# A change to a kernel

A Trainium2 kernel in Tile for eight cores. Each change is traced through the code before it is run; then its result is given, and at the end why.

## The inputs

From the reference program:

~~~python
kernel_name = 'mk_xattn_ffn_d2_seqx_r8_1f18a5'
~~~

The reference program's inputs, by name, type and shape, before any split over the cores:

~~~text
x: bfloat16 [8, 128, 128]
ctx_768: bfloat16 [8, 128, 96]
L0_xattn_Wq: bfloat16 [128, 128]
L0_xattn_bq: bfloat16 [128]
L0_xattn_Wkv: bfloat16 [256, 96]
L0_xattn_bkv: bfloat16 [256]
L0_xattn_Wo: bfloat16 [128, 128]
L0_xattn_bo: bfloat16 [128]
L0_ffn_router_w: bfloat16 [8, 128]
L0_ffn_expert_fc: bfloat16 [8, 128, 512]
L0_ffn_expert_proj: bfloat16 [8, 128, 512]
L1_xattn_Wq: bfloat16 [128, 128]
L1_xattn_bq: bfloat16 [128]
L1_xattn_Wk: bfloat16 [96, 128]
L1_xattn_bk: bfloat16 [128]
L1_xattn_Wv: bfloat16 [96, 128]
L1_xattn_bv: bfloat16 [128]
L1_xattn_Wo: bfloat16 [128, 128]
L1_xattn_bo: bfloat16 [128]
L1_ffn_Wg: bfloat16 [128, 8]
L1_ffn_bg: bfloat16 [8]
L1_ffn_W1: bfloat16 [8, 128, 256]
L1_ffn_b1: bfloat16 [8, 256]
L1_ffn_W2: bfloat16 [8, 256, 128]
L1_ffn_b2: bfloat16 [8, 128]
~~~

## The kernel

This version passes the check below.

~~~python
import math
import concourse.tile as tile
from concourse import bass, mybir
BF = mybir.dt.bfloat16
F32 = mybir.dt.float32
U32 = mybir.dt.uint32
I32 = mybir.dt.int32
ALU = mybir.AluOpType
ACT = mybir.ActivationFunctionType
AX = mybir.AxisListType
ENG = mybir.EngineType
SCALE = 1.0 / math.sqrt(8.0)
CLAMP = 10000.0
THRESH = 4096
Z_MIN, Z_MAX = 1e-20, 1e25
def input_shard_spec():
    b = ("core_a", "core_b", "hbm")
    return {"x": (b, None, None), "ctx_768": (b, None, None)}
def kernel(tc, ins, outs):
    nc = tc.nc
    out = outs[0]
    pe, dve, act, pool = nc.tensor, nc.vector, nc.scalar, nc.gpsimd
    mm = pe.matmul
    with (
        tc.sbuf_pool(name="sb", bufs=1) as sb,
        tc.sbuf_pool(name="wk", bufs=2) as wk,
        tc.psum_pool(name="pbig", bufs=4) as pbig,
        tc.psum_pool(name="psm", bufs=2) as psm,
        tc.psum_pool(name="pacc", bufs=2) as pacc,
        tc.manual_schedule(engines={ENG.PE, ENG.DVE, ENG.Activation, ENG.Pool, ENG.SP}),
    ):
        def T(shape, dt, name):
            return sb.tile(shape, dt, name=name)
        def small(shape, dt, name):
            return psm.tile(shape, dt, name=name, tag="small")
        def bank(shape, name):
            return pbig.tile(shape, F32, name=name, tag="big")
        ident = T([128, 128], BF, "ident")
        ones = T([128, 512], BF, "ones")
        eps = T([128, 1], F32, "eps")
        iota8 = T([128, 8], F32, "iota8")
        v1 = [T([128, 16, 9], BF, f"v1_{i}") for i in range(2)]
        wkp = [T([97, 4, 136], BF, f"wkp{i}") for i in range(2)]
        bkv = T([97, 256], BF, "bkv")
        wv0 = T([97, 16, 8], BF, "wv0")
        ctxT = T([97, 128], BF, "ctxT")
        e8 = T([8, 8, 128], BF, "e8")
        xs = T([128, 128], BF, "xs")
        ctx = T([128, 96], BF, "ctx")
        wkv = T([128, 2, 96], BF, "wkv")
        wq0 = T([128, 128], BF, "wq0")
        wo0 = T([128, 128], BF, "wo0")
        rw = T([8, 128], BF, "rw")
        fc = T([128, 8, 512], BF, "fc")
        proj = T([128, 8, 512], BF, "proj")
        wq1 = T([128, 128], BF, "wq1")
        wk1 = T([97, 128], BF, "wk1")
        wv1 = T([97, 128], BF, "wv1")
        wo1 = T([128, 128], BF, "wo1")
        wg = T([128, 8], BF, "wg")
        w1 = T([128, 8, 256], BF, "w1")
        w2 = T([128, 8, 2, 128], BF, "w2")
        b1 = T([8, 256], BF, "b1")
        row = T([1, 2048 + 64], BF, "row")
        ROW = {}
        off = 0
        for n, w in (("L0_xattn_bq", 128), ("L0_xattn_bo", 128),
                     ("L1_xattn_bq", 128), ("L1_xattn_bo", 128), ("L1_ffn_bg", 8), ("L1_ffn_b2", 1024)):
            ROW[n] = row[0:1, off:off + w]
            off += w
        def ldrow(n, dst=None):
            src = ins[n][:] if len(ins[n].shape) == 1 else ins[n][:].flatten()
            nc.sync.dma_start(out=ROW[n] if dst is None else dst, in_=src.unsqueeze(0))
        nc.sync.dma_start(out=xs[:], in_=ins["x"][0])
        act.dma_start(out=ctx[:], in_=ins["ctx_768"][0])
        nc.sync.dma_start(out=wkv[:], in_=ins["L0_xattn_Wkv"].rearrange("(a p) c -> p a c", p=128))
        nc.sync.dma_start(out=wq0[:], in_=ins["L0_xattn_Wq"][:, :])
        ldrow("L0_xattn_bkv", bkv[96:97, :])
        act.preload_act_table_set("natural_log_exp_and_others")
        ldrow("L0_xattn_bq")
        nc.sync.dma_start(out=wo0[:], in_=ins["L0_xattn_Wo"][:, :])
        ldrow("L0_xattn_bo")
        nc.sync.dma_start(out=rw[:], in_=ins["L0_ffn_router_w"][:, :])
        nc.sync.dma_start(out=wk1[0:96, :], in_=ins["L1_xattn_Wk"][:, :])
        ldrow("L1_xattn_bk", wk1[96:97, :])
        nc.sync.dma_start(out=wv1[0:96, :], in_=ins["L1_xattn_Wv"][:, :])
        ldrow("L1_xattn_bv", wv1[96:97, :])
        nc.sync.dma_start(out=wq1[:], in_=ins["L1_xattn_Wq"][:, :])
        ldrow("L1_xattn_bq")
        ldrow("L1_xattn_bo")
        nc.sync.dma_start(out=wo1[:], in_=ins["L1_xattn_Wo"][:, :])
        nc.sync.dma_start(out=wg[:], in_=ins["L1_ffn_Wg"][:, :])
        ldrow("L1_ffn_bg")
        nc.sync.dma_start(out=b1[:], in_=ins["L1_ffn_b1"][:, :])
        ldrow("L1_ffn_b2")
        dve.memset(ones[:, 0:128], 1.0)
        pool.memset(ident[:], 1.0)
        pool.affine_select(out=ident[:], in_=ident[:], compare_op=ALU.is_equal, fill=0.0, base=0,
                           pattern=[[-1, 128]], channel_multiplier=1)
        dve.memset(eps[:], 1e-5)
        dve.memset(wkp[0][:], 0.0)
        dve.memset(ctxT[96:97, :], 1.0)
        for i in range(2):
            dve.memset(v1[i][:, :, 8:9], 1.0)
        pool.memset(wkp[1][:], 0.0)
        pool.memset(ones[:, 128:512], 1.0)
        for e in range(0, 8, 2):
            pool.dma_start(out=proj[:, e:e + 2], in_=ins["L0_ffn_expert_proj"][e:e + 2].rearrange("e d h -> d e h"))
        for e in range(0, 8, 2):
            pool.dma_start(out=fc[:, e:e + 2], in_=ins["L0_ffn_expert_fc"][e:e + 2].rearrange("e d h -> d e h"))
        def lhs_pad(t, v):
            f = t.rearrange("c v k -> c (v k)")
            return f[:, 128 * v:128 * v + 128]
        fast = [True]
        spare = [None]
        def warm(n):
            if fast[0] and n > 0:
                if spare[0] is None:
                    spare[0] = pacc.tile([128, 512], F32, name="acc", tag="acc")
                for _ in range(n):
                    mm(spare[0][:, 0:128], lhsT=ones[:, 0:128], rhs=ones[:, 0:128], start=True, stop=True)
        def take():
            t = spare[0]
            spare[0] = None
            return pacc.tile([128, 512], F32, name="acc", tag="acc") if t is None else t
        def transpose_ps(src, rows, cols, name="tp"):
            ps = small([cols, rows], BF, name)
            pe.transpose(ps[:], src, ident[:rows, :rows])
            return ps
        def copy(eng, out_, in_):
            if eng is act:
                act.copy(out=out_, in_=in_)
            else:
                eng.tensor_copy(out=out_, in_=in_)
        def transpose(src, rows, cols, name, eng=dve):
            ps = transpose_ps(src, rows, cols)
            dst = T([cols, rows], BF, name)
            copy(eng, dst[:], ps[:])
            return dst
        def stats(src):
            st = wk.tile([128, 6], F32, name="st", tag="st")
            dve.bn_stats(out=st[:], in_=src)
            mv = wk.tile([128, 2], F32, name="mv", tag="mv")
            dve.bn_aggr(out=mv[:], in_=st[:])
            lg = wk.tile([128, 1], F32, name="lg", tag="lg")
            act.activation(lg[:], mv[:, 1:2], ACT.Ln, bias=eps[:])
            rs = wk.tile([128, 1], F32, name="rs", tag="rs")
            act.activation(rs[:], lg[:], ACT.Exp, scale=-0.5)
            return mv, rs
        def normal(src, mv, rs, name):
            xn = T([128, 128], BF, "xn" + name)
            dve.tensor_scalar(out=xn[:], in0=src, scalar1=mv[:, 0:1], scalar2=rs[:], op0=ALU.subtract, op1=ALU.mult)
            return xn
        def normalize(src, mv, rs, name):
            return transpose(normal(src, mv, rs, name)[:], 128, 128, "xT" + name)
        def keys(i):
            kps = bank([128, 4, 128], "kps")
            for v in range(4):
                mm(kps[:, v], lhsT=lhs_pad(wkp[i][:], v), rhs=ctxT[:], start=True, stop=True)
            k = T([128, 4, 128], BF, f"kexp{i}")
            act.copy(out=k[:].rearrange("r v m -> r (v m)"), in_=kps[:].rearrange("r v m -> r (v m)"))
            return k
        def values(i, w, eng):
            vps = small([128, 16, 8], F32, "vps")
            mm(vps[:], lhsT=ctxT[:], rhs=w, start=True, stop=True)
            copy(eng, v1[i][:, :, 0:8], vps[:])
        warm(21)
        mv, rs = stats(xs[:])
        copy(dve, ctxT[0:96, :], transpose_ps(ctx[:], 128, 96)[:])
        warm(3)
        ps = small([96, 2, 128], BF, "tp2")
        for a in range(2):
            pe.transpose(ps[:, a], wkv[:, a], ident[:])
        wkvh = ps[:].rearrange("c a (h k j) -> c (a h) k j", h=8, k=2)
        bkvh = bkv[96:97, :].rearrange("o (h k j) -> o h k j", h=16, k=2)
        def pad_dst(t):
            return t.rearrange("c v (q k) -> c v q k", k=8)[:, :, 0:16:4, :]
        act.copy(out=pad_dst(wkp[0][0:96]), in_=wkvh[:, :, 0, :].rearrange("c (p v) j -> c v p j", v=4))
        act.copy(out=wv0[0:96], in_=wkvh[:, :, 1, :])
        xn = normal(xs[:], mv, rs, "0")
        dve.tensor_copy(out=pad_dst(wkp[0][96:97]), in_=bkvh[:, :, 0, :].rearrange("o (p v) j -> o v p j", v=4))
        warm(1)
        wq0T = transpose(wq0[:], 128, 128, "wq0T")
        xT = transpose(xn[:], 128, 128, "xT0")
        dve.tensor_copy(out=wv0[96:97], in_=bkvh[:, :, 1, :])
        kexp0 = keys(0)
        tasks = []
        def bg(n=1):
            for _ in range(min(n, len(tasks))):
                for f in tasks.pop(0):
                    f()
        projT = T([128, 8, 4, 128], BF, "projT")
        def proj_task(e, eng):
            t = []
            def f():
                t.append(small([128, 4, 128], BF, "tpp"))
                for c in range(4):
                    pe.transpose(t[0][:, c], proj[:, e, c * 128:(c + 1) * 128], ident[:])
            def g():
                copy(eng, projT[:, e].rearrange("h c d -> h (c d)"), t[0][:].rearrange("h c d -> h (c d)"))
            return f, g
        recs = T([128, 2, 16], F32, "recs")
        def query(xT, wqT, bq):
            qps = small([128, 128], F32, "qps")
            mm(qps[:], lhsT=bq, rhs=ones[0:1, 0:128], start=True, stop=False)
            mm(qps[:], lhsT=wqT, rhs=xT[:], start=False, stop=True)
            q = wk.tile([128, 128], BF, name="q", tag="q")
            dve.tensor_copy(out=q[:], in_=qps[:])
            return q
        def mix(O, rec):
            dve.reciprocal(out=rec, in_=O[:, :, 8])
            On = wk.tile([128, 16, 8], BF, name="On", tag="On")
            dve.tensor_tensor(out=On[:], in0=O[:, :, 0:8], in1=rec.unsqueeze(2).to_broadcast([128, 16, 8]), op=ALU.mult)
            return On
        def attention(i, q, kexp, v, hook, fill):
            O = take()[:, 0:144].rearrange("q (h j) -> q h j", j=9)
            S = []
            for p in range(4):
                S.append(bank([128, 4, 128], "S"))
                r = slice(32 * p, 32 * p + 32)
                for j in range(4):
                    mm(S[p][:, j], lhsT=kexp[r, j, :], rhs=q[r, :], start=True, stop=True)
            PT = []
            for p in range(4):
                pt = wk.tile([128, 512], BF, name="PT", tag="PT", bufs=4)
                act.activation(pt[:], S[p][:].rearrange("k v q -> k (v q)"), ACT.Exp, scale=SCALE)
                PT.append(pt)
            for p in range(4):
                hook(p)
                warm(fill[p])
                av(O, PT[p], v, p)
            return mix(O, recs[:, i])
        def attention_max(q, kexp, v, clamp):
            O = take()[:, 0:144].rearrange("q (h j) -> q h j", j=9)
            for p in range(4):
                S = bank([128, 4, 128], "S")
                r = slice(32 * p, 32 * p + 32)
                for j in range(4):
                    mm(S[:, j], lhsT=q[r, :], rhs=kexp[r, j, :], start=True, stop=True)
                sc = wk.tile([128, 4, 128], F32, name="sc", tag="sc")
                dve.tensor_scalar(out=sc[:], in0=S[:], scalar1=SCALE, scalar2=None, op0=ALU.mult)
                if clamp:
                    dve.tensor_scalar(out=sc[:], in0=sc[:], scalar1=clamp, scalar2=-clamp, op0=ALU.min, op1=ALU.max)
                mx = wk.tile([128, 4], F32, name="mx", tag="mx")
                dve.tensor_reduce(out=mx[:], in_=sc[:], axis=AX.X, op=ALU.max)
                dve.tensor_tensor(out=sc[:], in0=sc[:], in1=mx[:].unsqueeze(2).to_broadcast([128, 4, 128]), op=ALU.subtract)
                P = wk.tile([128, 4, 128], BF, name="P", tag="P")
                act.activation(P[:].rearrange("q v k -> q (v k)"), sc[:].rearrange("q v k -> q (v k)"), ACT.Exp)
                ps = small([128, 4, 128], BF, "tpp")
                for j in range(4):
                    pe.transpose(ps[:, j], P[:, j], ident[:])
                pt = wk.tile([128, 512], BF, name="PT", tag="PT", bufs=4)
                dve.tensor_copy(out=pt[:], in_=ps[:].rearrange("k v q -> k (v q)"))
                av(O, pt, v, p)
            rec = wk.tile([128, 16], F32, name="rec", tag="rec")
            return mix(O, rec[:])
        def av(O, pt, v, p):
            for i in range(4):
                mm(O[:, 4 * p + i, :], lhsT=pt[:, i * 128:(i + 1) * 128], rhs=v[:, 4 * p + i, :], start=True, stop=True)
        def ffn0(xT, acc):
            m80 = T([128, 8], F32, "m80")
            i80 = T([128, 8], U32, "i80")
            i80f = T([128, 1], F32, "i80f")
            oh = T([128, 8], F32, "oh")
            def up0(e):
                h = bank([128, 4, 128], "h")
                for c in range(4):
                    mm(h[:, c], lhsT=fc[:, e, c * 128:(c + 1) * 128], rhs=xT[:], start=True, stop=True)
                return h
            hs = {0: up0(0), 1: up0(1)}
            lps = small([128, 8], F32, "lps")
            mm(lps[:], lhsT=xT[:], rhs=rwT[:], start=True, stop=True)
            hs[2] = up0(2)
            hs[3] = up0(3)
            dve.max(out=m80[:], in_=lps[:])
            dve.max_index(out=i80[:], in_max=m80[:], in_values=lps[:])
            dve.tensor_copy(out=i80f[:], in_=i80[:, 0:1])
            dve.tensor_scalar(out=oh[:], in0=iota8[:], scalar1=i80f[:], scalar2=None, op0=ALU.is_equal)
            sq = {}
            o2 = {}
            POOLSQ = (1, 3, 5)
            def act0(e):
                r = wk.tile([128, 512], BF, name="r", tag="r", bufs=6)
                hv = hs[e][:].rearrange("h c t -> h (c t)")
                if e == 2:
                    dve.tensor_scalar(out=r[:], in0=hv, scalar1=0.0, scalar2=None, op0=ALU.max)
                else:
                    act.activation(r[:], hv, ACT.Relu)
                s = wk.tile([128, 512], BF, name="s", tag="s", bufs=6)
                if e == 7:
                    act.activation(s[:], r[:], ACT.Square)
                else:
                    (pool if e in POOLSQ else dve).tensor_tensor(out=s[:], in0=r[:], in1=r[:], op=ALU.mult)
                sq[e] = s
            def down0(e):
                o2[e] = small([128, 128], F32, "o2s") if len(o2) % 2 else take()
                for c in range(4):
                    mm(o2[e][:, 0:128], lhsT=sq[e][:, c * 128:(c + 1) * 128], rhs=projT[:, e, c], start=c == 0, stop=c == 3)
            acc_ = [acc]
            def comb0(e):
                n = wk.tile([128, 128], F32, name="nacc", tag="xacc", bufs=3)
                dve.scalar_tensor_tensor(out=n[:], in0=o2[e][:, 0:128], scalar=oh[:, e:e + 1], in1=acc_[0][:], op0=ALU.mult, op1=ALU.add)
                acc_[0] = n
            DOWN = {1: (0,), 3: (2, 1), 5: (4, 3), 6: (6,), 7: (5, 7)}
            COMB = {2: (0,), 4: (2,), 5: (1,), 6: (4, 3), 7: (6, 5, 7)}
            for e in range(8):
                act0(e)
                if e + 4 < 8:
                    hs[e + 4] = up0(e + 4)
                for k in DOWN.get(e, ()):
                    down0(k)
                for k in COMB.get(e, ()):
                    comb0(k)
            return acc_[0]
        mine = T([128, 128], BF, "mine")
        def ffn1(On, x2h, x2l, check=None):
            y = take()[:, 0:128]
            mm(y, lhsT=ones[0:1, 0:128], rhs=ROW["L1_xattn_bo"], start=True, stop=False)
            mm(y, lhsT=ident[:], rhs=x2h[:], start=False, stop=False)
            mm(y, lhsT=ident[:], rhs=x2l[:], start=False, stop=False)
            def bias1(k):
                h = bank([128, 2, 2, 128], "h1")
                for c in range(2):
                    mm(h[:, c], lhsT=b1[:, c::2], rhs=e8[:, 2 * k:2 * k + 2, :], start=c == 0, stop=False, skip_group_check=True)
                return h
            def bias2(k):
                o = take() if k < 2 else bank([128, 512], "o2b")
                o = o[:, 0:256].rearrange("t (j d) -> t j d", j=2)
                mm(o, lhsT=ones[0:1, 0:128], rhs=ROW["L1_ffn_b2"][:, 256 * k:256 * k + 256], start=True, stop=False, skip_group_check=True)
                return o
            hb = [bias1(0)]
            oT = transpose(On[:].rearrange("q h j -> q (h j)"), 128, 128, "oT1")
            hb.append(bias1(1))
            mm(y, lhsT=oT[:], rhs=wo1[:], start=False, stop=True)
            mv, rs = stats(y)
            act.preload_act_table(ACT.Gelu)
            if check:
                check[0]()
            x3 = T([128, 128], F32, "x3")
            hb.append(bias1(2))
            o2 = [bias2(0)]
            warm(14)
            xn = T([128, 128], BF, "xn3")
            dve.tensor_scalar(out=xn[:], in0=y, scalar1=mv[:, 0:1], scalar2=rs[:], op0=ALU.subtract, op1=ALU.mult)
            dve.tensor_copy(out=x3[:], in_=y)
            hb.append(bias1(3))
            lps = small([128, 8], F32, "lps")
            mm(lps[:], lhsT=ones[0:1, 0:128], rhs=ROW["L1_ffn_bg"], start=True, stop=False)
            xT = transpose(xn[:], 128, 128, "xT3")
            def up1(k):
                for c in range(2):
                    for j in range(2):
                        mm(hb[k][:, c, j], lhsT=w1[:, 2 * k + j, c::2], rhs=xT[:], start=False, stop=c == 1 and j == 1, skip_group_check=True)
            mm(lps[:], lhsT=xT[:], rhs=wg[:], start=False, stop=True)
            for k in range(4):
                up1(k)
            o2.append(bias2(1))
            m8 = T([128, 8], F32, "m81")
            i8 = T([128, 8], U32, "i81")
            i8f = T([128, 2], F32, "i8f")
            nm = T([128, 1], F32, "nm")
            th = T([128, 8], F32, "th")
            mk = T([128, 8], F32, "mk")
            mk2 = T([128, 8], F32, "mk2")
            rt = T([128, 8], F32, "rt")
            ge = T([128, 8], F32, "ge")
            zz = T([128, 1], F32, "zz")
            sm = T([128, 1], F32, "sm")
            dn = T([128, 1], F32, "dn")
            gl = {}
            def gelu(k):
                g_ = wk.tile([128, 2, 2, 128], BF, name="gl", tag="gl", bufs=4)
                act.activation(g_[:].rearrange("h a b t -> h (a b t)"), hb[k][:].rearrange("h a b t -> h (a b t)"), ACT.Gelu)
                gl[k] = g_
            dve.max(out=m8[:], in_=lps[:])
            dve.tensor_scalar(out=nm[:], in0=m8[:, 0:1], scalar1=-0.1, scalar2=None, op0=ALU.mult)
            dve.max_index(out=i8[:], in_max=m8[:], in_values=lps[:])
            act.activation(th[:], lps[:], ACT.Tanh, scale=0.1, bias=nm[:])
            gelu(0)
            dve.tensor_copy(out=i8f[:], in_=i8[:, 0:2])
            dve.tensor_scalar(out=mk[:], in0=iota8[:], scalar1=i8f[:, 0:1], scalar2=None, op0=ALU.is_equal)
            dve.scalar_tensor_tensor(out=mk2[:], in0=iota8[:], scalar=i8f[:, 1:2], in1=mk[:], op0=ALU.is_equal, op1=ALU.add)
            dve.tensor_scalar(out=th[:], in0=th[:], scalar1=-1.0, scalar2=1.0, op0=ALU.mult, op1=ALU.add)
            dve.reciprocal(out=rt[:], in_=th[:])
            dve.scalar_tensor_tensor(out=ge[:], in0=rt[:], scalar=0.5, in1=mk2[:], op0=ALU.subtract, op1=ALU.mult, accum_out=sm[:])
            r4 = T([128, 4], F32, "r4")
            pool.tensor_tensor(out=r4[:], in0=rt[:, 0:4], in1=rt[:, 4:8], op=ALU.add)
            pool.tensor_tensor(out=r4[:, 0:2], in0=r4[:, 0:2], in1=r4[:, 2:4], op=ALU.add)
            pool.tensor_tensor(out=zz[:], in0=r4[:, 0:1], in1=r4[:, 1:2], op=ALU.add)
            pool.tensor_scalar(out=zz[:], in0=zz[:], scalar1=1e-9, scalar2=-4e-9, op0=ALU.mult, op1=ALU.add)
            pool.tensor_tensor(out=zz[:], in0=zz[:], in1=sm[:], op=ALU.add)
            acc_ = {}
            def down1(k):
                for j in range(2):
                    for c in range(2):
                        mm(o2[k][:, j], lhsT=gl[k][:, c, j], rhs=w2[:, 2 * k + j, c], start=False, stop=c == 1, skip_group_check=True)
            def comb1(k):
                for j in range(2):
                    e = 2 * k + j
                    n = wk.tile([128, 128], F32, name="nacc", tag=f"yacc{j}", bufs=2)
                    if k:
                        dve.scalar_tensor_tensor(out=n[:], in0=o2[k][:, j], scalar=ge[:, e:e + 1], in1=acc_[j][:], op0=ALU.mult, op1=ALU.add)
                    else:
                        dve.tensor_scalar(out=n[:], in0=o2[k][:, j], scalar1=ge[:, e:e + 1], scalar2=None, op0=ALU.mult)
                    acc_[j] = n
            for k in range(4):
                if k:
                    gelu(k)
                if k < 2:
                    o2.append(bias2(k + 2))
                down1(k)
                comb1(k)
                if k == 2:
                    dve.reciprocal(out=dn[:], in_=zz[:])
                if check and k in (1, 2):
                    check[k]()
            xa = T([128, 128], F32, "xa")
            dve.scalar_tensor_tensor(out=xa[:], in0=acc_[0][:], scalar=dn[:], in1=x3[:], op0=ALU.mult, op1=ALU.add)
            dve.scalar_tensor_tensor(out=mine[:], in0=acc_[1][:], scalar=dn[:], in1=xa[:], op0=ALU.mult, op1=ALU.add)
        def split(x):
            hi = T([128, 128], BF, "hi")
            lo = T([128, 128], BF, "lo")
            pool.tensor_copy(out=hi[:], in_=x[:])
            pool.tensor_tensor(out=lo[:], in0=x[:], in1=hi[:], op=ALU.subtract)
            return hi, lo
        tasks += [proj_task(e, dve) for e in range(3)]
        wo0T = T([128, 128], BF, "wo0T")
        rwT = T([128, 8], BF, "rwT")
        pool.tensor_copy(out=pad_dst(wkp[1][:]), in_=wk1[:].rearrange("c (p v j) -> c v p j", p=4, v=4))
        pool.iota(iota8[:], pattern=[[1, 8]], base=0, channel_multiplier=0, allow_small_or_imprecise_dtypes=True)
        later = []
        def hook0(p):
            if p == 0:
                copy(dve, rwT[:], transpose_ps(rw[:], 8, 128)[:])
            if p < 3:
                bg(1)
            else:
                later.append(keys(1))
                values(1, wv1[:], act)
        q = query(xT, wq0T[:], ROW["L0_xattn_bq"])
        values(0, wv0[:].rearrange("c h j -> c (h j)"), act)
        copy(dve, wo0T[:], transpose_ps(wo0[:], 128, 128)[:])
        warm(3)
        On = attention(0, q, kexp0, v1[0], hook0, (0, 0, 0, 0))
        kexp1 = later[0]
        x1 = take()[:, 0:128]
        mm(x1, lhsT=ident[:], rhs=xs[:], start=True, stop=False)
        mm(x1, lhsT=ones[0:1, 0:128], rhs=ROW["L0_xattn_bo"], start=False, stop=False)
        p3 = proj_task(3, act)
        p3[0]()
        oT = transpose(On[:].rearrange("q h j -> q (h j)"), 128, 128, "oT0")
        p3[1]()
        mm(x1, lhsT=oT[:], rhs=wo0T[:], start=False, stop=True)
        p4 = proj_task(4, act)
        p4[0]()
        p4[1]()
        mv, rs = stats(x1)
        warm(8)
        xn = normal(x1, mv, rs, "1")
        p5, p6, p7 = proj_task(5, act), proj_task(6, dve), proj_task(7, dve)
        p5[0]()
        p5[1]()
        p6[0]()
        p6[1]()
        acc = wk.tile([128, 128], F32, name="acc", tag="xacc", bufs=3)
        act.copy(out=acc[:], in_=x1)
        warm(4)
        tp = transpose_ps(xn[:], 128, 128)
        xT = T([128, 128], BF, "xT1")
        dve.tensor_copy(out=xT[:], in_=tp[:])
        p7[0]()
        p7[1]()
        x2 = ffn0(xT, acc)
        pool.dma_start(out=w1[:], in_=ins["L1_ffn_W1"].rearrange("e d h -> d e h"))
        pool.dma_start(out=w2[:], in_=ins["L1_ffn_W2"].rearrange("e (h c) d -> h e c d", c=2))
        pool.tensor_copy(out=e8[:], in_=ident[0:8, 0:8].unsqueeze(2).to_broadcast([8, 8, 128]))
        mv, rs = stats(x2[:])
        x2h, x2l = split(x2)
        warm(22)
        xT = normalize(x2[:], mv, rs, "2")
        warm(2)
        On = attention(1, query(xT, wq1[:], ROW["L1_xattn_bq"]), kexp1, v1[1], lambda p: None, (8, 7, 6, 0))
        okc = T([128, 1], I32, "okc")
        below = T([128, 32], F32, "below")
        above = T([128, 32], F32, "above")
        good = T([128, 32], BF, "good")
        okp = []
        def check_rows():
            r = recs[:].rearrange("q l h -> q (l h)")
            pool.tensor_scalar(out=below[:], in0=r, scalar1=1.0 / Z_MIN, scalar2=None, op0=ALU.is_lt)
            pool.tensor_scalar(out=above[:], in0=r, scalar1=1.0 / Z_MAX, scalar2=None, op0=ALU.is_gt)
            pool.tensor_tensor(out=good[:], in0=above[:], in1=below[:], op=ALU.mult)
        def check_sum():
            okp.append(small([1, 32], F32, "okp"))
            mm(okp[0][:], lhsT=ones[:, 0:1], rhs=good[:], start=True, stop=True)
        def check_count():
            with nc.allow_low_precision("a count up to 4096"):
                dve.tensor_reduce(out=okc[0:1, :], in_=okp[0][:], axis=AX.X, op=ALU.add)
        ffn1(On, x2h, x2l, check=(check_rows, check_sum, check_count))
        nok = nc.values_load(okc[0:1, 0:1], engines=[ENG.PE, ENG.DVE, ENG.Activation, ENG.Pool, ENG.SP], min_val=0, max_val=4096)
        with tc.If(nok < THRESH, preferred_fallthrough_block=False):
            fast[0] = False
            act.preload_act_table_set("natural_log_exp_and_others")
            mv, rs = stats(xs[:])
            xT = normalize(xs[:], mv, rs, "s0")
            On = attention_max(query(xT, wq0T[:], ROW["L0_xattn_bq"]), kexp0, v1[0], None)
            x1 = take()[:, 0:128]
            mm(x1, lhsT=ident[:], rhs=xs[:], start=True, stop=False)
            mm(x1, lhsT=ones[0:1, 0:128], rhs=ROW["L0_xattn_bo"], start=False, stop=False)
            oT = transpose(On[:].rearrange("q h j -> q (h j)"), 128, 128, "oTs")
            mm(x1, lhsT=oT[:], rhs=wo0T[:], start=False, stop=True)
            mv, rs = stats(x1)
            xT = normalize(x1, mv, rs, "s1")
            acc = wk.tile([128, 128], F32, name="acc", tag="xacc", bufs=3)
            act.copy(out=acc[:], in_=x1)
            x2 = ffn0(xT, acc)
            mv, rs = stats(x2[:])
            x2h, x2l = split(x2)
            xT = normalize(x2[:], mv, rs, "s2")
            On = attention_max(query(xT, wq1[:], ROW["L1_xattn_bq"]), kexp1, v1[1], CLAMP)
            ffn1(On, x2h, x2l)
        every = T([64, 8, 2, 128], BF, "every")
        with tc.collective(replica_groups=[list(range(8))], shared_outs=[every], sems=1) as cc:
            (recv,) = cc.sems
            cc.remote_dma_broadcast_einops(every, mine[:], remote_sem=recv, repeat="R (p two) f -> S p R two f", sizes={"two": 2})
            cc.wait_inc(recv, 16, acquire=[every])
        nc.sync.dma_start(out=out.rearrange("b (p two) d -> p b (two d)", two=2), in_=every.rearrange("p b two d -> p b (two d)"))
~~~

## The check

Each version is built for the chip and then run in the instruction-level simulator with its race detector on. The run must end, and the outputs must be finite and agree with the reference within bounds. A version can fail by a data race, a semaphore race, a deadlock, NaN or inf, wrong values, a read of memory that it has not written, or a refusal by the build. The simulator fills memory that was never written with NaN and refuses most reads of bytes that still belong to an earlier tile. Tile gives a tile its slot at its first write; tiles of one tag take their slots in the order in which the code first writes them, while other ready work may be reordered; a deadlock over slots is found when the kernel is built.

## Change 1, to the kernel above

~~~diff
--- before.py
+++ after.py
@@ -181,6 +181,7 @@
         dve.tensor_copy(out=pad_dst(wkp[0][96:97]), in_=bkvh[:, :, 0, :].rearrange("o (p v) j -> o v p j", v=4))
         warm(1)
         wq0T = transpose(wq0[:], 128, 128, "wq0T")
+        warm(3)
         xT = transpose(xn[:], 128, 128, "xT0")
         dve.tensor_copy(out=wv0[96:97], in_=bkvh[:, :, 1, :])
         kexp0 = keys(0)
@@ -328,9 +329,11 @@
                 o = o[:, 0:256].rearrange("t (j d) -> t j d", j=2)
                 mm(o, lhsT=ones[0:1, 0:128], rhs=ROW["L1_ffn_b2"][:, 256 * k:256 * k + 256], start=True, stop=False, skip_group_check=True)
                 return o
+            warm(4)
             hb = [bias1(0)]
             oT = transpose(On[:].rearrange("q h j -> q (h j)"), 128, 128, "oT1")
             hb.append(bias1(1))
+            warm(3)
             mm(y, lhsT=oT[:], rhs=wo1[:], start=False, stop=True)
             mv, rs = stats(y)
             act.preload_act_table(ACT.Gelu)
@@ -408,6 +411,8 @@
                     gelu(k)
                 if k < 2:
                     o2.append(bias2(k + 2))
+                if k == 0:
+                    warm(6)
                 down1(k)
                 comb1(k)
                 if k == 2:
@@ -441,11 +446,12 @@
         values(0, wv0[:].rearrange("c h j -> c (h j)"), act)
         copy(dve, wo0T[:], transpose_ps(wo0[:], 128, 128)[:])
         warm(3)
-        On = attention(0, q, kexp0, v1[0], hook0, (0, 0, 0, 0))
+        On = attention(0, q, kexp0, v1[0], hook0, (3, 3, 3, 2))
         kexp1 = later[0]
         x1 = take()[:, 0:128]
         mm(x1, lhsT=ident[:], rhs=xs[:], start=True, stop=False)
         mm(x1, lhsT=ones[0:1, 0:128], rhs=ROW["L0_xattn_bo"], start=False, stop=False)
+        warm(3)
         p3 = proj_task(3, act)
         p3[0]()
         oT = transpose(On[:].rearrange("q h j -> q (h j)"), 128, 128, "oT0")
@@ -478,8 +484,10 @@
         x2h, x2l = split(x2)
         warm(22)
         xT = normalize(x2[:], mv, rs, "2")
-        warm(2)
-        On = attention(1, query(xT, wq1[:], ROW["L1_xattn_bq"]), kexp1, v1[1], lambda p: None, (8, 7, 6, 0))
+        warm(3)
+        q = query(xT, wq1[:], ROW["L1_xattn_bq"])
+        warm(4)
+        On = attention(1, q, kexp1, v1[1], lambda p: None, (10, 8, 7, 3))
         okc = T([128, 1], I32, "okc")
         below = T([128, 32], F32, "below")
         above = T([128, 32], F32, "above")
~~~

### Trace

1. The hunks in order.
 - `warm(3)` between the `wq0T` and `xT0` transposes: more PE matmuls into the spare tile of tag "acc" (pool `pacc`, bufs=2).
 - In `ffn1`, `warm(4)` before `hb = [bias1(0)]` and `warm(3)` before the closing matmul of `y`: tag "acc".
 - In the last loop of `ffn1`, `if k == 0: warm(6)` between `o2.append(bias2(k + 2))` and `down1(k)`: tag "acc".
 - `attention(0, ...)` fills go from (0,0,0,0) to (3,3,3,2): tag "acc".
 - `warm(3)` after the first two matmuls of `x1`: tag "acc".
 - `warm(2)` becomes `warm(3)`, `query` is pulled out of the call, `warm(4)` follows, and fills become (10,8,7,3): tag "acc" again; `q` has tag "q".

2. The mechanism. `warm` allocates a tile only when `spare[0] is None`, and each matmul writes `spare[0][:, 0:128]`. `take()` hands over the spare, or a new tile if there is none. Tag "acc" has two slots; `pbig` has 4 and `psm` 2, so the 8 PSUM banks are all used. The tiles are numbered A1, A2, and so on below, with slots s0 and s1. `tc.manual_schedule` lists PE, DVE, Activation, Pool and SP, so each engine's instructions keep the order in which they are written.

3. Operands of the added matmuls: `ones[:, 0:128]` as both operands, BF16, K=128, N=128, output F32 in one bank. `dve.memset(ones[:, 0:128], 1.0)` precedes everything. The form is that of the first `warm(21)`. Legal, and written before it is read.

4. First hunk. `warm(21)` makes A1 (s0), and the later `warm(3)` and `warm(1)` use it. The new `warm(3)` finds A1 as spare and writes it again. No allocation; PE order settles the overwrites, and each has `start=True`. Closed by `if spare[0] is None:`.

5. Attention 0. `O = take()[:, 0:144]` takes A1 and leaves the spare None. At p=0 the new fill `warm(3)` allocates A2. Question: is s1 free? Nothing has used it, so yes. At p=1, 2, 3 the fills reuse A2. The `av` matmuls write A1 in another bank, so the bits that a `start=True` matmul clears are not those of `O`. Then `x1 = take()` gives A2, whose first matmul has `start=True` and overwrites the warm data. Closes.

6. `warm(3)` after the two opening matmuls of `x1`. The spare is None, so A3 is made; its slot is s0, held by A1 (`O`). The last readers of A1 are in `mix`: `dve.reciprocal` and `dve.tensor_tensor`. Question: does `mix` need a PE instruction behind this warm? It needs the `av` matmuls, which come earlier on PE. DVE work before `mix` is the copies from `bg(1)` and `rwT`, whose transposes are earlier on PE as well. So PE waits a little and goes on. The open accumulation of `x1` is in s1; A3 is in s0. The Trainium skill's PSUM page says a first matmul clears bits over its own bank and quadrants only, so `x1` keeps its partial sum.

7. On to `ffn0`. `warm(8)` and `warm(4)` reuse A3. `down0` calls `take()` when `len(o2)` is even: e=0 gets A3 (s0), e=1 gets A4 (s1, after the readers of `x1`), e=3 gets A5 (s0), e=5 gets A6 (s1). Each reuse waits for a `comb0` already placed: e=3 is at step 5, where `comb0(1)` follows the downs, but A5 needs only A3, whose `comb0(0)` came at step 2. A6 needs A4, whose `comb0(1)` came at step 5. Closes.

8. Layer 1 attention. `warm(22)` makes A7 (s0, after `comb0(3)` of step 6). `warm(3)` and `warm(4)` reuse it. `query` has been moved into a variable with the same arguments; the old call evaluated it at the same place, before the body of `attention`. `take()` makes A7 into `O`. Fill `warm(10)` makes A8 (s1, after `comb0(5)`); 8, 7 and 3 reuse it. Closes.

9. Opening of `ffn1`. `y = take()[:, 0:128]` is A8. Three matmuls open `y`. The new `warm(4)` makes A9 in s0, which waits for `mix` on A7; that DVE work depends on earlier PE matmuls only. The later `warm(3)` reuses A9, between parts of the group in `y`, but in the other bank. Closes.

10. `o2 = [bias2(0)]`: k=0 uses `take()`, so A9 becomes `o2[0]`, spare None. `warm(14)` then makes A10, whose slot is s1 and held by `y`. Readers of `y` still to come are `xn` and `x3` on DVE, written after the warm but on another engine. They need `mv`, `rs` and the stopped `y`, all from earlier PE work. No cycle. `o2.append(bias2(1))` calls `take()` and gets A10 as `o2[1]`; spare None.

11. The loop, k=0. `o2.append(bias2(2))` has k+2=2, not below 2, so it takes a bank of tag "big"; the `hb[0]` slot is released by `gelu(0)`, earlier on ACT. Now `warm(6)`: the spare is None, so `pacc.tile(...)` creates A11. Question: which slot can it take? s0 is A9 = `o2[0]`, s1 is A10 = `o2[1]`.

12. Remaining accesses of A9: `down1(0)`, `mm(o2[k][:, j], ...)` on PE, then `comb1(0)` on DVE, which reads `o2[0]`. Both are written after `warm(6)`. Remaining accesses of A10: `down1(1)` and `comb1(1)`, in trip k=1, later still. So neither slot can be released before PE passes the warm.

13. The PE order is `bias2(2)`, `warm(6)`, `down1(0)`. The first write of A11 waits for the release of A9; that release waits for `comb1(0)`, which waits for `down1(0)`, which stands behind the warm on the same PE stream. This is a cycle. Question: could `down1(0)` be pulled forward, since it is not a first write of an "acc" tile? PE is named in `manual_schedule`, so its order is the written one. Question: does `warm` skip here? `fast[0]` is still True and n is 6, so no. In the kernel before the change nothing asked for an "acc" slot between `bias2(1)` and the end of this loop.

14. Remaining places. At k=1, 2, 3 the `if k == 0` is false. In the `If` body `fast[0]` is False, so every warm is a no-op there.

15. Weighing. The changes of steps 4 to 10 close: each new "acc" tile waits for readers that need only earlier PE work. The `warm(6)` in the loop wants a third live tile from a two-slot tag before the matmuls that would free one. This does not depend on data or timing, and a cycle over slots is found at build. The forecast is a deadlock.

Verdict before the run: it deadlocks (chance of passing: 5 in 100).

### Result

The version deadlocked.

~~~text
concourse.bass_interp.DeadlockException: Deadlock detected!
Tile acc_813 (needed by I-814, InstMatmult from kernel.py::121) is waiting for a slot of tag 'acc' (without tag= or offset=, a tile's tag is its name) of pool 'pacc' (bufs=2); all of that tag's slots are held by acc_700, acc_736.
If the tiles on a line above must be live at the same time, raise bufs= for their tag or give some of them another tag.
Core 0, ins I-815, InstMatmult from kernel.py::121 deadlocked waiting for instruction I-814, InstMatmult from kernel.py::121 to start in instruction I-815
Core 0, ins I-816, InstMatmult from kernel.py::121 deadlocked waiting for instruction I-815, InstMatmult from kernel.py::121 to start in instruction I-816
Core 0, ins I-820, InstMatmult from kernel.py::399 deadlocked waiting for instruction I-819, InstMatmult from kernel.py::121 to start in instruction I-820
Core 0, ins I-821, InstMatmult from kernel.py::399 deadlocked waiting for instruction I-820, InstMatmult from kernel.py::399 to start in instruction I-821
Core 0, ins I-822, InstMatmult from kernel.py::399 deadlocked waiting for instruction I-821, InstMatmult from kernel.py::399 to start in instruction I-822
Core 0, ins I-823, InstMatmult from kernel.py::399 deadlocked waiting for instruction I-821, InstMatmult from kernels/tile_own_8
~~~

## Trying a fix

Steps 11 to 13 found it. acc_813 is A11, first written by I-814, the first matmul of `warm(6)` (line 121); the holders acc_700 and acc_736 are A9 and A10. I-820 to I-822 at line 399 are `down1(0)`, queued behind it. The message is cut at its end.

~~~diff
--- before.py
+++ after.py
@@ -358,4 +358,5 @@
             for k in range(4):
                 up1(k)
+            warm(6)
             o2.append(bias2(1))
             m8 = T([128, 8], F32, "m81")
@@ -412,6 +413,4 @@
                 if k < 2:
                     o2.append(bias2(k + 2))
-                if k == 0:
-                    warm(6)
                 down1(k)
                 comb1(k)
~~~

Before `bias2(1)` the spare is still A10, made by `warm(14)`, so six more matmuls need no slot. `bias2(1)` then takes A10 and its `start=True` overwrites them. The matmuls stay ahead of `down1(0)`, and at most two "acc" tiles are live. In the `If` body `warm` does nothing and `take()` makes the tile. The remaining risk is a fault in another hunk that the deadlock hid; steps 4 to 10 show none. Chance of passing: 94 in 100.

The patched version passed the check.

The run confirms that six matmuls placed before `bias2(1)` fit in the spare that `warm(14)` made, and that the deadlock hid no second fault that this check finds. The patched version was not run on a chip. The patch cures the fault for the check. It gives up only the place of `warm(6)` between `bias2(2)` and `down1(0)`; no other place needs mending.

## Why change 1 failed

The deciding rule is that a tag's slots are all the live tiles it can have, and with all of them held a new tile's first write waits for some holder's last access. If each holder still has an access that stands behind that write on an in-order engine, or that needs work standing there, the wait cannot end. Here the last accesses are the reads in `comb1` on DVE, and they need the `down1` matmuls that stand behind the warm on PE. It comes from `bufs=2`, the engines listed in `tc.manual_schedule` and the message. Before the change the loop asked for no "acc" tile, because `bias2(2)` and `bias2(3)` use tag "big".

On a chip. The build stops while the instructions are being ordered, so no program exists and nothing reaches a chip.

The trace in hindsight. The forecast of a deadlock was right, and steps 11 to 13 decided it. Step 13's question whether `down1(0)` could move ahead is settled by the message, which shows it waiting behind the warm matmuls. The other added warms, closed in steps 4 to 10, stay in the patched version, which passed with all of them together.

To carry over. When a filler call that may allocate a tile is added, check whether its spare was already handed out, and count the live tiles of its tag at that point. If all slots are held, see whether some holder's remaining accesses, on whatever engine, can finish without anything that stands behind the call on its in-order engine. The DVE reads of `y` that are written after `warm(14)` can, so that call is safe; if no holder's accesses can, the call waits for ever.
